# A change to a kernel

A Trainium2 kernel in raw Bass. Each change is traced through the code before it is run; then its result is given, and at the end why.

## The inputs

From the reference program:

~~~python
kernel_name = 'mk_decoder_preln_d2_seqx_r8_7e9d53'
~~~

The reference program's inputs, by name, type and shape:

~~~text
x: float32 [64, 64, 128]
ctx_1024: float32 [64, 64, 128]
L0_attn_log_Lam_real: float32 [64]
L0_attn_Lam_imag: float32 [64]
L0_attn_B_real: float32 [64, 128]
L0_attn_B_imag: float32 [64, 128]
L0_attn_C_real: float32 [128, 64]
L0_attn_C_imag: float32 [128, 64]
L0_attn_D: float32 [128]
L0_attn_log_dt: float32 [1]
L0_attn_W_out: float32 [128, 128]
L0_attn_b_out: float32 [128]
L0_ffn_centroids: float32 [8, 128]
L0_ffn_routing_bias: float32 [8]
L0_ffn_Wfc_r: float32 [8, 512, 128]
L0_ffn_Wproj_r: float32 [8, 128, 512]
L0_ffn_Wfc_sh: float32 [2, 512, 128]
L0_ffn_Wproj_sh: float32 [2, 128, 512]
L1_attn_Wq: float32 [512, 128]
L1_attn_Wk: float32 [512, 128]
L1_attn_Wv: float32 [1024, 128]
L1_attn_Wg: float32 [1024, 128]
L1_attn_Wo: float32 [128, 1024]
L1_attn_gn_weight: float32 [1024]
L1_attn_gn_bias: float32 [1024]
L1_xattn_wq: float32 [128, 128]
L1_xattn_bq: float32 [128]
L1_xattn_wk: float32 [128, 128]
L1_xattn_bk: float32 [128]
L1_xattn_wv: float32 [128, 128]
L1_xattn_bv: float32 [128]
L1_ffn_Wg: float32 [128, 8]
L1_ffn_bg: float32 [8]
L1_ffn_W1: float32 [8, 128, 512]
L1_ffn_b1: float32 [8, 512]
L1_ffn_W2: float32 [8, 512, 128]
L1_ffn_b2: float32 [8, 128]
~~~

## The kernel

This version passes the check below. Parts that the changes do not touch are left out, as marked.

~~~python
from contextlib import ExitStack
import math
import numpy as np
import concourse.bass as bass
from concourse import mybir
F32 = mybir.dt.float32
F32R = mybir.dt.float32r
I32 = mybir.dt.int32
ACT = mybir.ActivationFunctionType
ALU = mybir.AluOpType
AXIS = mybir.AxisListType
P = 128
D = 128
BATCH, SEQ = 64, 64
TOKENS = BATCH * SEQ
TILES = TOKENS // P
EPS = 1e-5
def need(eng, sem, value):
    if isinstance(value, int) and value <= 0:
        return
    eng.wait_ge(sem, value)
def skewed(eng, items, depth, step, unroll=2, peeled=1, between=None):
    for s in range(peeled * unroll):
        step(s // unroll, s % unroll)
    if between:
        between()
    with eng.Fori(peeled, items // unroll) as i:
        for k in range(unroll):
            step(i, k)
    for s in range(items, items + depth):
        step(s // unroll, s % unroll)
def live(m, items):
    return not isinstance(m, int) or 0 <= m < items
class Program:
# ... lines 35 to 40 left out
        self.X = self.sbuf("X", [P, TILES, D])
        self.stats = self.sbuf("stats", [P, TILES, 6])
        self.mean = self.sbuf("mean", [P, TILES])
        self.rstd = self.sbuf("rstd", [P, TILES])
        self.var = self.sbuf("var", [P, TILES])
        self.minus_half = self.sbuf("minus_half", [P, TILES])
        self.ident = self.sbuf("ident", [P, P])
# ... lines 48 to 54 left out
        before, self.indirect_count = self.indirect_count, self.indirect_count + 16 * TOP_K * GTILES * groups // 2
# ... lines 56 to 70 left out
    def banks(self, name, ctx):
        return [ctx.enter_context(self.nc.psum_tensor(f"{name}_bank{b}", [P, 512], F32)) for b in range(8)]
# ... lines 73 to 78 left out
        step = g.sem(f"{name}_ln_stat_step")
# ... lines 80 to 112 left out
GROUP = 4
# ... lines 114 to 123 left out
def ssm_tables(g, t):
    nc, dram = g.nc, g.dram
    with ExitStack() as ctx:
        def sb(name, shape, dt=F32):
            return g.sbuf(f"ssm_{name}", shape, dt, ctx)
# ... lines 129 to 140 left out
        step = g.sem("ssm_table_step")
# ... lines 142 to 145 left out
        with nc.Block() as block:
# ... lines 147 to 155 left out
            def _(act):
# ... lines 157 to 168 left out
                for dst, src in loads:
                    act.dma_start(dst, src).then_inc(loaded, 16)
# ... lines 171 to 174 left out
                nc.scalar.activation(mag[:], lam[:], ACT.Exp, scale=-1.0).then_inc(mag_ready, 1)
# ... lines 176 to 252 left out
def ssm_phase(g):
    nc = g.nc
    with ExitStack() as ctx:
        def sb(name, shape):
            return g.sbuf(f"ssm_{name}", shape, ctx=ctx)
# ... lines 258 to 264 left out
        xn = [sb(f"xn{k}", [P, GROUP, D]) for k in range(2)]
# ... lines 266 to 275 left out
        S = {k: g.sem(f"ssm_{k}") for k in names}
        batch = lambda ap: ap.rearrange("p (b t) -> p b t", t=SEQ)
        over = lambda ap: ap.unsqueeze(1).to_broadcast([P, GT // SEQ, SEQ])
        N = GROUPS
        with nc.Block() as block:
            @block.vector
            def _(dve):
                def layernorm(s):
# ... lines 284 to 286 left out
                    for j in range(GROUP):
                        i = GROUP * s + j
                        last = dve.tensor_scalar(xn[s % 2][:, j, :], g.X[:, i, :], g.mean[:, i:i + 1],
                                                 g.rstd[:, i:i + 1], ALU.subtract, ALU.mult)
                    last.then_inc(S["xn_ready"], 1)
                layernorm(0)
                for s in range(N + 2):
# ... lines 294 to 314 left out
                    if 0 <= m < N:
                        dve.wait_ge(S["out_in_psum"], m + 1)
                        dve.wait_ge(S["bias_added"], m + 1)
                        tiles = g.X[:, GROUP * m:GROUP * m + GROUP, :]
                        dve.tensor_tensor(tiles, bank_o[m % 2][:].rearrange("p (j d) -> p j d", d=D), tiles,
                                          ALU.add).then_inc(S["x_updated"], 1)
                        dve.wait_ge(S["x_updated"], m + 1)
                        for i in range(GROUP * m, GROUP * m + GROUP):
                            dve.bn_stats(g.stats[:, i, :], g.X[:, i, :])
            @block.gpsimd
            def _(pool):
                rest_of_rstd(g, pool, S["rstd_ready"])
                for s in range(N + 1):
# ... lines 328 to 333 left out
                    if s < N:
# ... lines 335 to 337 left out
                        tiles = g.X[:, GROUP * s:GROUP * s + GROUP, :]
                        pool.tensor_tensor(tiles, tiles, t["b_out"][:].unsqueeze(1).to_broadcast([P, GROUP, D]),
                                           ALU.add).then_inc(S["bias_added"], 1)
            @block.scalar
            def _(act):
                for s in range(N):
                    act.wait_ge(S["xnT_in_psum"], s + 1)
                    need(act, S["out_in_psum"], s - 2)
                    nc.scalar.activation(xnT[s % 3][:], bank_t[s % 2][:], ACT.Copy).then_inc(S["xnT_ready"], 1)
            @block.tensor
            def _(pe):
                def transpose(s):
                    pe.wait_ge(S["xn_ready"], s + 1)
                    need(pe, S["xnT_ready"], s - 1)
                    for j in range(GROUP):
                        last = pe.transpose(bank_t[s % 2][:, j * P:(j + 1) * P], xn[s % 2][:, j, :], g.ident[:])
                    last.then_inc(S["xnT_in_psum"], 1)
                transpose(0)
                for s in range(N + 2):
                    m = s - 2
                    if 0 <= m < N:
                        pe.wait_ge(S["z_cos_ready"], m + 1)
                        pe.wait_ge(S["z_sin_ready"], m + 1)
                        need(pe, S["x_updated"], m - 1)
                        for j in range(GROUP):
                            cols = slice(j * P, (j + 1) * P)
# ... lines 364 to 368 left out
                    if s < N:
                        pe.wait_ge(S["xnT_ready"], s + 1)
# ... lines 371 to 376 left out
HEADS, HEAD = 16, 8
QUAD = 4
QUADS = BATCH // QUAD
QKEYS = QUAD * SEQ
OCT = 8
OCTS = BATCH // OCT
OKEYS = OCT * SEQ
OTILES = OKEYS // P
class ContextProjection:
    def __init__(self, g, ctx):
        self.g = g
        self.ctxT = [g.sbuf(f"kv_ctxT{k}", [D, OCT, SEQ], ctx=ctx) for k in range(2)]
# ... lines 389 to 395 left out
    def sync(self, sp, between):
        dram = self.g.dram
        for dst, src in ((self.wk, "xa_wk"), (self.wv, "xa_wv"), (self.bk, "L1_xattn_bk")):
            sp.dma_start(dst[:], dram[src]).then_inc(self.weights, 16)
        def step(i, k):
            s = 2 * i + k
            need(sp, self.done, 2 * (s - 1))
            sp.dma_start(self.ctxT[k][:], dram["ctxT"][:, bass.ds(s * OCT, OCT), :]).then_inc(self.loaded[k], 16)
        skewed(sp, OCTS, 0, step, between=between)
    def tensor(self, pe, between):
        pe.wait_ge(self.weights, 48)
        def step(i, k):
            s = 4 * i + k
            octet, row = k // 2, k % 2 * QUAD
            pe.wait_ge(self.loaded[octet], 16 * (i + 1))
            need(pe, self.copied, s - 1)
            pe.matmul(self.bank_k[k % 2][:, 0:QKEYS], self.wk[:], self.ctxT[octet][:, row:row + QUAD, :],
                      start=True, stop=True)
            for b in range(QUAD):
                for half in range(2):
                    last = pe.matmul(self.bank_v[k % 2][64 * half:64 * half + 64, b, :],
                                     self.ctxT[octet][:, row + b, :], self.wv[:], start=True, stop=True)
            last.then_inc(self.done, 1)
        skewed(pe, QUADS, 0, step, 4, peeled=2, between=between)
    def scalar(self, act):
        act.wait_ge(self.weights, 48)
        g = self.g
        def step(i, k):
            s = 2 * i + k
            act.wait_ge(self.done, s + 1)
            g.nc.scalar.activation(g.kT[:, bass.ds(s * QKEYS, QKEYS)], self.bank_k[k][:, 0:QKEYS], ACT.Identity,
                                   bias=self.bk[:])
            g.nc.scalar.activation(g.v_twice[:, bass.ds(s * QUAD, QUAD), :], self.bank_v[k][:], ACT.Copy)\
                .then_inc(self.copied, 1)
        skewed(act, QUADS, 0, step)
def attention(g, name, projected):
    nc, dram, kT, v_twice = g.nc, g.dram, g.kT, g.v_twice
    with ExitStack() as ctx:
        def sb(n, shape):
            return g.sbuf(f"{name}_{n}", shape, ctx=ctx)
        if projected:
            wq, bq, bv = sb("wq", [D, D]), sb("bq", [D, 1]), sb("bv", [P, D])
            q = [sb(f"q{k}", [D, P]) for k in range(2)]
        else:
            v_rows = [sb(f"v_rows{k}", [P, OCT, D]) for k in range(2)]
# ... lines 441 to 460 stand in the diff
        S = {k: g.sem(f"{name}_{k}") for k in names}
        k_loaded = [g.sem(f"{name}_k_loaded{k}") for k in range(2)]
# ... lines 463 to 483 stand in the diff
            def _(sp):
                if projected:
                    for dst, src in ((wq[:], dram["xa_wq"]), (bq[:], dram["L1_xattn_bq"]),
                                     (bv[:], dram["L1_xattn_bv"].to_broadcast([P, D]))):
                        sp.dma_start(dst, src).then_inc(S["weights_loaded"], 16)
                def step(i, k):
                    j = 2 * i + k
                    if isinstance(j, int) and j == 1:
                        sp.wait_ge(S["second_cleared"], 1)
                    need(sp, S["scores_in_psum"], OTILES * (j - 1))
                    if not (isinstance(j, int) and j == 0):
                        for h in range(HEADS):
                            load_keys(sp, k, j, h)
                    if not projected:
                        need(sp, S["v_diag_ready"], j - 1)
                        for half in range(2):
                            sp.dma_start(v_rows[k][half * SEQ:(half + 1) * SEQ, :, :],
                                         dram["ctx"].rearrange("b t d -> t b d")[:, bass.ds(j * OCT, OCT), :])\
                                .then_inc(v_loaded[k], 16)
                skewed(sp, OCTS, 0, step)
            @block.gpsimd
            def _(pool):
                for k in range(2):
                    pool.memset(v_diag[k][:], 0.0).then_inc(S["v_cleared"], 1)
                pool.memset(ones[:], 1.0).then_inc(S["v_cleared"], 1)
                pool.wait_ge(S["v_cleared"], 3)
                for k in range(2):
                    for half in range(2):
                        pool.memset(v_diag[k][half * SEQ:(half + 1) * SEQ, :, :, half, HEAD:HEAD + 1], 1.0)\
                            .then_inc(S["ones_set"], 1)
                pool.wait_ge(S["ones_set"], 4)
                pool.memset(k_diag[1][:], 0.0).then_inc(S["second_cleared"], 1)
                pool.wait_ge(S["second_cleared"], 1)
                if projected:
                    pool.wait_ge(S["weights_loaded"], 48)
                def step(i, k):
                    j = 2 * i + k
# ... lines 521 to 528 stand in the diff
                        src = src.rearrange("p b (h c d) -> p b h c d", c=2, d=HEAD)[:, :, :, half, :]
# ... lines 530 to 567 stand in the diff
                        need(dve, S["shifted"], m - 1)
                        dve.tensor_reduce(top[b][:], bank_s[b][:], AXIS.X, ALU.max).then_inc(S["top_ready"], 1)
                        dve.wait_ge(S["top_ready"], m + 1)
                        need(dve, S["probT_in_psum"], m - 1)
                        dve.tensor_tensor(prob[b][:], bank_s[b][:],
                                          top[b][:].unsqueeze(2).to_broadcast([P, HEADS, SEQ]), ALU.subtract)\
                            .then_inc(S["shifted"], 1)
                    m = s - 5
                    if live(m, N):
                        dve.wait_ge(S["x_updated"], m + 1)
                        dve.bn_stats(g.stats[:, m, :], g.X[:, m, :])
                skewed(dve, N, 5, step, UNROLL)
            @block.scalar
# ... lines 581 to 588 stand in the diff
                        nc.scalar.activation(xnT[k % 2][:], bank_x[:, 0:P], ACT.Copy).then_inc(S["xnT_ready"], 1)
                    if projected and live(s, N):
                        act.wait_ge(S["q_in_psum"], s + 1)
                        need(act, S["scores_in_psum"], s - 1)
                        nc.scalar.activation(qT[k % 2][:], bank_x[:, P:2 * P], ACT.Identity, bias=bq[:])\
                            .then_inc(S["q_ready"], 1)
                    m = s - 2
                    if live(m, N):
                        act.wait_ge(S["probT_in_psum"], m + 1)
                        need(act, S["mixed_in_psum"], m - 1)
                        nc.scalar.activation(probT[k % 2][:], bank_t[:], ACT.Copy).then_inc(S["probT_ready"], 1)
                    m, b = s - 1, (k - 1) % 2
                    if live(m, N):
# ... lines 602 to 608 stand in the diff
                if projected:
# ... lines 610 to 631 stand in the diff
                        pe.matmul(bank_x[:, P:2 * P], wq[:], xnT[k % 2][:], start=True, stop=True)\
                            .then_inc(S["q_in_psum"], 1)
                    m, b = s - 2, (k - 2) % 2
                    if live(m, N):
                        pe.wait_ge(S["exp_ready"], m + 1)
                        need(pe, S["probT_ready"], m)
                        for hp in range(HEADS // 2):
                            last = pe.transpose(bank_t[:, hp, :],
                                                prob[b][:, 2 * hp:2 * hp + 2, :].rearrange("p h t -> p (h t)"),
                                                g.ident[:])
                        last.then_inc(S["probT_in_psum"], 1)
                    m, b = s - 3, (k - 3) % 2
                    if live(m, N):
                        octet = ((k - 3) // OTILES) % 2
                        pe.wait_ge(S["probT_ready"], m + 1)
                        pe.wait_ge(S["v_diag_ready"], 2 * i + (k - 3) // OTILES + 1)
                        need(pe, S["mixed_ready"], m)
                        for hp in range(HEADS // 2):
                            for row in range(2):
                                last = pe.matmul(
                                    bank_o[64 * row:64 * row + 64, 18 * hp:18 * hp + 18],
                                    probT[b][:, hp, 64 * row:64 * row + 64],
                                    v_diag[octet][:, 2 * ((k - 3) % OTILES) + row, hp, :, :].rearrange("p c d -> p (c d)"),
                                    start=True, stop=True)
                        last.then_inc(S["mixed_in_psum"], 1)
                skewed(pe, N, 3, step, UNROLL)
R_HEADS, R_KEY, R_VAL = 8, 64, 128
def retention_tables():
    freq = 1.0 / 10000.0 ** (np.arange(0, R_KEY, 2, dtype=np.float32) / np.float32(R_KEY))
    angle = (np.arange(P) % SEQ).astype(np.float32)[:, None] * freq[None, :].astype(np.float32)
    cos, sin = np.cos(angle.astype(np.float64)), np.sin(angle.astype(np.float64))
    gamma = 1.0 - np.exp2(-5.0 - np.arange(R_HEADS))
    rel = np.arange(SEQ)[None, :] - np.arange(SEQ)[:, None]
    decay = np.where(rel >= 0, gamma[:, None, None] ** np.maximum(rel, 0), 0.0) * R_KEY ** -0.5
    decay = np.tile(decay.transpose(1, 0, 2), (2, 1, 1))
    return (np.concatenate([cos, cos], 1).astype(np.float32), np.concatenate([-sin, sin], 1).astype(np.float32),
            decay.astype(np.float32))
def retention_phase(g):
    nc, dram = g.nc, g.dram
    with ExitStack() as ctx:
        def sb(n, shape):
            return g.sbuf(f"ret_{n}", shape, ctx=ctx)
        def ring(n, shape, size=2):
            return [sb(f"{n}{k}", shape) for k in range(size)]
        H, HP, W = R_HEADS, R_HEADS // 2, R_HEADS * R_VAL
        wqk, wv, wg = sb("wqk", [D, 1024]), sb("wv", [D, H, R_VAL]), sb("wg", [D, W])
        wo = sb("wo", [R_VAL, H, D])
        cos, sin, decay = sb("cos", [P, R_KEY]), sb("sin", [P, R_KEY]), sb("decay", [P, H, SEQ])
# ... lines 680 to 685 left out
        xn, xnT = ring("xn", [P, D]), ring("xnT", [D, P], 4)
        qk, turned = ring("qk", [P, 2, H, R_KEY]), ring("turned", [P, 2, H, R_KEY])
        q_diag, kT = ring("q_diag", [P, HP, 2, 2, SEQ]), ring("kT", [P, HP, P])
        v = ring("v", [P, H, R_VAL])
        s_diag = ring("s_diag", [P, H, 2, SEQ])
        square, normed = sb("square", [P, H, R_VAL]), ring("normed", [P, H, R_VAL])
        var, rstd = ring("var", [P, H]), ring("rstd", [P, H])
        minus_half = sb("minus_half", [P, H])
        gate, gated = ring("gate", [R_VAL, H, P]), ring("gated", [R_VAL, H, P])
        ps_qk, ps_vg, ps_t, ps_o = (ctx.enter_context(nc.psum_tensor(f"ret_ps{k}", [P, 1024], F32))
                                    for k in range(4))
        names = ("loaded", "cleared", "wv_step", "wv_ready", "xn_ready", "xnT_in_psum", "xnT_ready", "high_ready",
# ... lines 698 to 701 left out
                 "affine_dve", "affine_act", "gated_ready", "out_in_psum", "x_updated", "half_set", "all_rstd_ready")
        S = {k: g.sem(f"ret_{k}") for k in names}
        N, UNROLL = TILES, 4
        DVE_HEADS = H // 2
        heads = lambda ap: ap.rearrange("p (h c) -> p h c", c=R_VAL)
        def load(sp):
            for dst, src in ((wv, "ret_wv"), (wqk, "ret_wqk"), (cos, "ret_cos"), (sin, "ret_sin"),
                             (decay, "ret_decay"), (wg, "ret_wg"), (wo, "ret_wo"), (gn_w, "ret_gn_w"),
                             (gn_b, "ret_gn_b")):
                sp.dma_start(dst[:], dram[src]).then_inc(S["loaded"], 16)
        row_statistics(g, "ret", load, split=True)
        with nc.Block() as block:
            @block.gpsimd
            def _(pool):
# ... lines 716 to 722 left out
                def step(i, k):
                    s = UNROLL * i + k
                    m, b = s - 2, k % 2
                    if live(m, N):
                        pool.wait_ge(S["var_ready"], m + 1)
                        need(pool, S["normed_ready"], m - 1)
                        pool.tensor_tensor(rstd[b][:], var[b][:], minus_half[:], ALU.pow).then_inc(S["rstd_ready"], 1)
                    if live(s, N):
                        pool.wait_ge(S["turned_ready"], s + 1)
                        pool.tensor_tensor(qk[k % 2][:], qk[k % 2][:], turned[k % 2][:], ALU.add)\
                            .then_inc(S["qk_ready"], 1)
                skewed(pool, N, 2, step, UNROLL)
            @block.vector
            def _(dve):
                dve.wait_ge(S["loaded"], 16 * 9)
                dve.tensor_reduce(wv_mean[:], wv[:], AXIS.X, ALU.add).then_inc(S["wv_step"], 1)
# ... lines 739 to 741 left out
                dve.tensor_tensor(wv[:], wv[:], wv_mean[:].unsqueeze(2).to_broadcast([D, H, R_VAL]),
                                  ALU.subtract).then_inc(S["wv_ready"], 1)
                flat_wv = wv[:].rearrange("p h c -> p (h c)")
                for low, full, high, ready in ((wqk_low[:], wqk[:], wqk_high[:], S["wqk_high_ready"]),
                                               (wv_low[:], flat_wv, wv_high[:], S["wv_high_ready"])):
                    dve.wait_ge(ready, 1)
                    dve.tensor_tensor(low, full, high, ALU.subtract).then_inc(S["w_low_ready"], 1)
                dve.wait_ge(S["cleared"], 4)
                def step(i, k):
                    s = UNROLL * i + k
# ... lines 752 to 759 left out
                    if live(m, N):
                        dve.wait_ge(S["square_ready"], m + 1)
                        need(dve, S["rstd_ready"], m - 1)
                        dve.tensor_reduce(var[b][:], square[:], AXIS.X, ALU.add).then_inc(S["sum_ready"], 1)
# ... lines 764 to 767 left out
                    if live(m, N):
                        dve.wait_ge(S["qk_in_psum"], m + 1)
                        need(dve, S["qkT_in_psum"], m - 1)
                        src = ps_qk[:].rearrange("p (a e) -> p a e", e=R_KEY)
                        fold = lambda ap: ap.rearrange("p q h e -> p (q h) e")
                        dve.tensor_tensor(fold(qk[b][:]), src,
                                          cos[:].unsqueeze(1).to_broadcast([P, 2 * H, R_KEY]), ALU.mult)
                    m = s - 4
                    if live(m, N):
                        dve.wait_ge(S["out_in_psum"], m + 1)
                        dve.tensor_tensor(g.X[:, m, :], ps_vg[:, 0:D], g.X[:, m, :], ALU.add)\
                            .then_inc(S["x_updated"], 1)
# ... lines 780 to 794 left out
                    if live(m, N):
                        dve.wait_ge(S["scores_in_psum"], m + 1)
                        need(dve, S["mixed_in_psum"], m - 1)
                        for row in range(2):
                            rows = slice(64 * row, 64 * row + 64)
# ... lines 800 to 803 left out
                    if live(s, N):
                        need(dve, S["xnT_in_psum"], s - 1)
                        dve.tensor_scalar(xn[k % 2][:], g.X[:, s, :], g.mean[:, bass.ds(s, 1)],
                                          g.rstd[:, bass.ds(s, 1)], ALU.subtract, ALU.mult)\
                            .then_inc(S["xn_ready"], 1)
                    m = s - 4
                    if live(m, N):
                        dve.wait_ge(S["x_updated"], m + 1)
# ... lines 812 to 820 left out
                    if live(s, N):
                        dve.wait_ge(S["xnT_ready"], s + 1)
# ... lines 823 to 826 left out
                skewed(dve, N, 4, step, UNROLL, between=lambda: dve.wait_ge(S["all_rstd_ready"], 1))
            @block.scalar
            def _(act):
# ... lines 830 to 835 left out
                def step(i, k):
                    ahead, place = UNROLL * i + k, k
                    s, k = ahead - 1, (k - 1) % UNROLL
                    m = s - 2
                    if live(m, N):
                        act.wait_ge(S["mixed_in_psum"], m + 1)
                        need(act, S["sum_ready"], m)
                        nc.scalar.activation(square[:], heads(ps_o[:]), ACT.Square).then_inc(S["square_ready"], 1)
                    m, b = s - 1, (k - 1) % 2
                    if live(m, N):
                        act.wait_ge(S["qkT_in_psum"], m + 1)
                        need(act, S["scores_in_psum"], m - 1)
                        for half in range(2):
                            rows = slice(64 * half, 64 * half + 64)
# ... lines 850 to 855 left out
                    if live(s, N):
                        act.wait_ge(S["v_in_psum"], s + 1)
                        need(act, S["mixed_in_psum"], s - 1)
                        nc.scalar.activation(v[k % 2][:], heads(ps_vg[:]), ACT.Copy).then_inc(S["v_ready"], 1)
                    m, b = s - 2, k % 2
                    if live(m, N):
                        act.wait_ge(S["gate_in_psum"], m + 1)
                        need(act, S["gated_ready"], m - 1)
                        nc.scalar.activation(gate[b][:], heads(ps_vg[:]), ACT.Silu).then_inc(S["gate_ready"], 1)
                    if live(ahead, N):
                        act.wait_ge(S["xnT_in_psum"], ahead + 1)
                        need(act, S["v_in_psum"], ahead - 1)
                        nc.scalar.activation(x_high[place % 2][:], ps_qk[:, 0:P], ACT.Copy).then_inc(S["high_ready"], 1)
                        need(act, S["gate_in_psum"], ahead - 3)
                        nc.scalar.activation(xnT[place][:], ps_qk[:, 0:P], ACT.Copy).then_inc(S["xnT_ready"], 1)
                    if live(m, N):
                        act.wait_ge(S["normedT_in_psum"], m + 1)
                        need(act, S["out_in_psum"], m - 1)
                        for h in range(DVE_HEADS, H):
                            last = nc.scalar.activation(gated[b][:, h, :], ps_t[:, h * P:(h + 1) * P], ACT.Identity,
                                                        bias=gn_b[:, h:h + 1], scale=gn_w[:, h:h + 1])
# ... lines 877 to 879 left out
            def _(pe):
# ... lines 881 to 886 left out
                def step(i, k):
                    ahead, even = UNROLL * i + k, k % 2
# ... lines 889 to 955 left out
                    if live(ahead, N):
                        pe.wait_ge(S["xn_ready"], ahead + 1)
                        need(pe, S["turned_ready"], ahead)
                        pe.transpose(ps_qk[:, 0:P], xn[even][:], g.ident[:]).then_inc(S["xnT_in_psum"], 1)
# ... lines 960 to 970 left out
EXPERTS, FFN = 8, 512
FT = FFN // P
BIG = 1.0e38
TOP_K = 2
MOVED = 4
# ... lines 976 to 980 left out
def route(g, name, spec, f):
    nc, dram = g.nc, g.dram
    with ExitStack() as own:
        def sb(n, shape):
            return g.sbuf(f"{name}_{n}", shape, ctx=own)
        by_token = [P, TILES, EXPERTS]
        gate_w, gate_b = sb("gate_w", [D, EXPERTS]), sb("gate_b", [P, EXPERTS])
        rank, before, all_ones = sb("rank", [P, EXPERTS]), sb("before", [P, P]), sb("all_ones", [P, P])
        parts, N = spec["parts"], f["tiles"]
# ... lines 990 to 992 left out
        xn, xnT = [sb(f"xn_tile{k}", [P, D]) for k in range(4)], [sb(f"xnT{k}", [D, P]) for k in range(4)]
        zeros = sb("zeros", [P, 1024])
        logit, key, score, both = sb("logit", by_token), sb("key", by_token), sb("score", by_token), sb("both", by_token)
        first, second, place = sb("first", by_token), sb("second", by_token), sb("place", by_token)
        top, rec = sb("top", [P, TILES]), sb("rec", [P, TILES])
        ones_row, per_tile, running, over = (sb(k, by_expert) for k in ("ones_row", "per_tile", "running", "over"))
        earlier, count, tiles = sb("earlier", [P, V]), sb("count", [P, V]), sb("tiles", [P, V])
        tile_end, offset = sb("tile_end", [P, V]), sb("offset", [P, V])
        ended, owner = sb("ended", [1, N, EXPERTS]), sb("tile_owner", [1, N])
        bank_x = [own.enter_context(nc.psum_tensor(f"{name}_xT_psum{k}", [P, 512], F32)) for k in range(4)]
# ... lines 1003 to 1007 left out
        S = {k: g.sem(f"{name}_r_{k}") for k in names}
# ... lines 1009 to 1014 left out
        def load(sp):
            for dst, src in loads:
                sp.dma_start(dst, src).then_inc(S["loaded"], 16)
        row_statistics(g, name, load, split=True)
        with nc.Block() as block:
            @block.sync
            def _(sp):
                for dst, src in f["loads"]:
                    sp.dma_start(dst, src).then_inc(f["loaded"], 16)
# ... lines 1024 to 1031 left out
            def _(dve):
# ... lines 1033 to 1037 left out
                def xn_step(i, k):
                    s = 4 * i + k
                    if live(s, TILES):
                        need(dve, S["xnT_in_psum"], s - 3)
                        dve.tensor_scalar(xn[k][:], g.X[:, s, :], g.mean[:, bass.ds(s, 1)],
                                          g.rstd[:, bass.ds(s, 1)], ALU.subtract, ALU.mult)\
                            .then_inc(S["xn_ready"], 1)
                skewed(dve, TILES, 0, xn_step, 4, between=lambda: dve.wait_ge(S["rstd_ready"], 1))
                dve.wait_ge(S["loaded"], 16 * n_loads)
                dve.wait_ge(S["logits_in_psum"], TILES)
# ... lines 1048 to 1063 left out
                if spec["kind"] == "sigmoid":
# ... lines 1065 to 1070 left out
                    dve.tensor_tensor(f["pair"][:], f["pair"][:], top[:].unsqueeze(1).to_broadcast([P, TOP_K, TILES]),
                                      ALU.subtract).then_inc(S["exp_in"], 1)
                    dve.wait_ge(S["exp_out"], 2)
                else:
                    dve.tensor_tensor(place[:], logit[:], bc(top), ALU.subtract).then_inc(S["exp_in"], 1)
# ... lines 1076 to 1110 left out
                for part in range(parts):
                    rows = place[:, tiles_of(part), :]
# ... lines 1113 to 1136 left out
            def _(act):
                def step(i, k):
                    s = 4 * i + k
                    act.wait_ge(S["xnT_in_psum"], s + 1)
                    need(act, S["logits_in_psum"], s - 3)
                    nc.scalar.activation(xnT[k][:], bank_x[k][:, 0:P], ACT.Copy).then_inc(S["xnT_ready"], 1)
                    if spec["shared"]:
                        nc.scalar.activation(f["xnT"][:, bass.ds(s * P, P)], bank_x[k][:, 0:P], ACT.Copy)\
                            .then_inc(S["kept"], 1)
                skewed(act, TILES, 0, step, 4)
                if spec["kind"] == "sigmoid":
                    act.wait_ge(S["both_ready"], 1)
                    nc.scalar.activation(score[:], bank_l[:], ACT.Exp, scale=-1.0).then_inc(S["exp_out"], 1)
                    act.wait_ge(S["exp_in"], 1)
                    nc.scalar.activation(f["pair"][:], f["pair"][:], ACT.Exp).then_inc(S["exp_out"], 1)
                else:
                    act.wait_ge(S["exp_in"], 1)
                    nc.scalar.activation(score[:], place[:], ACT.Exp).then_inc(S["exp_out"], 1)
            @block.tensor
            def _(pe):
                pe.wait_ge(S["loaded"], 16 * n_loads)
                def step(i, k):
                    s = 4 * i + k
                    if live(s, TILES):
                        pe.wait_ge(S["xn_ready"], s + 1)
                        need(pe, S["kept"] if spec["shared"] else S["xnT_ready"], s - 3)
                        pe.transpose(bank_x[k][:, 0:P], xn[k][:], g.ident[:]).then_inc(S["xnT_in_psum"], 1)
                    m, b = s - 2, (k - 2) % 4
                    if live(m, TILES):
                        pe.wait_ge(S["xnT_ready"], m + 1)
                        pe.matmul(bank_l[:, m, :], xnT[b][:], gate_w[:], start=True, stop=True)\
                            .then_inc(S["logits_in_psum"], 1)
# ... lines 1169 to 1173 left out
class SharedExpert:
    def __init__(self, g, name, ctx, spec, f, e):
        self.g, self.spec, self.f, self.e = g, spec, f, e
        self.hidden = [g.sbuf(f"{name}_hidden{k}", [P, FT, GT], ctx=ctx) for k in range(2)]
        self.bank_h = [ctx.enter_context(g.nc.psum_tensor(f"{name}_hidden_psum{k}", [P, GT], F32)) for k in range(4)]
        self.bank_y = [ctx.enter_context(g.nc.psum_tensor(f"{name}_y_psum{k}", [P, 4, D], F32)) for k in range(2)]
# ... lines 1180 to 1183 left out
        def step(i, k):
            s = 2 * i + k
            if live(s, GROUPS):
                for j in range(FT):
                    need(pe, self.hidden_ready, FT * (s - 1) + j + 1)
                    pe.matmul(self.bank_h[j][:], f["w_up"][:, e, j * P:(j + 1) * P], f["xnT"][:, bass.ds(s * GT, GT)],
                              start=True, stop=True).then_inc(self.up_done, 1)
            m, b = s - 1, (k - 1) % 2
            if live(m, GROUPS):
                pe.wait_ge(self.hidden_ready, FT * (m + 1))
                need(pe, self.y_added, m - 1)
                for t in range(GTILES):
                    for j in range(FT):
                        last = pe.matmul(self.bank_y[b][:, t, :], self.hidden[b][:, j, t * P:(t + 1) * P],
                                         f["w_down"][:, e, j, :], start=(j == 0), stop=(j == FT - 1))
                last.then_inc(self.y_in_psum, 1)
        skewed(pe, GROUPS, 1, step, peeled=2)
    def scalar(self, act):
        def step(i, k):
            s = 2 * i + k
            for j in range(FT):
                act.wait_ge(self.up_done, FT * s + j + 1)
                need(act, self.y_in_psum, s - 1)
                self.g.nc.scalar.activation(self.hidden[k][:, j, :], self.bank_h[j][:], self.spec["gelu"])\
                    .then_inc(self.hidden_ready, 1)
        skewed(act, GROUPS, 0, step, peeled=2)
# ... lines 1210 to 1223 left out
class Scatter:
    def __init__(self, g, name, ctx, f, part):
# ... lines 1226 to 1230 left out
        self.xn = [g.sbuf(f"{name}_xn{k}", [P, GTILES, D], ctx=ctx) for k in range(2)]
        self.slots_ready, self.xn_ready = g.sem(f"{name}_slots_ready"), g.sem(f"{name}_xn_ready")
        self.scattered, self.base = g.indirect_transfers(self.groups)
    def gpsimd(self, pool):
        def step(i, k):
            s = 2 * i + k
            self.turn(pool, s, (self.xn_ready, GTILES * (s + 1)), (self.slots_ready, s + 1))
            for t in range(GTILES):
                for n in range(TOP_K):
                    pool.indirect_dma_start(
                        out=self.slots[:, :],
                        out_offset=bass.IndirectOffsetOnAxis(ap=self.group_slots[k][:, n, t:t + 1], axis=0),
                        in_=self.xn[k][:, t, :], in_offset=None).then_inc(self.scattered[k], 16)
# ... lines 1244 to 1251 left out
    def tile(self, dve, i, k, t):
        g, tile = self.g, self.first_tile + GTILES * (2 * i + k) + t
        dve.tensor_scalar(self.xn[k][:, t, :], g.X[:, tile, :], g.mean[:, bass.ds(tile, 1)],
                          g.rstd[:, bass.ds(tile, 1)], ALU.subtract, ALU.mult).then_inc(self.xn_ready, 1)
# ... lines 1256 to 1269 left out
        self.rows = [g.sbuf(f"{name}_rows{k}", [P, GTILES, TOP_K, D], ctx=ctx) for k in range(2)]
# ... lines 1271 to 1274 left out
        def step(i, k):
            s = 2 * i + k
            self.turn(pool, s, (self.added[1], GTILES * (s - 1)), (self.slots_ready, s + 1))
            for t in range(GTILES):
                for n in range(TOP_K):
                    pool.indirect_dma_start(
                        out=self.rows[k][:, t, n, :], out_offset=None, in_=self.slots[:, :],
                        in_offset=bass.IndirectOffsetOnAxis(ap=self.group_slots[k][:, n, t:t + 1], axis=0))\
                        .then_inc(self.gathered[k], 16)
# ... lines 1284 to 1291 left out
    def add(self, dve, i, k, t, n):
        tile = self.first_tile + GTILES * (2 * i + k) + t
        x = self.g.X[:, tile, :]
        dve.scalar_tensor_tensor(out=x, in0=self.rows[k][:, t, n, :], scalar=self.f[f"weight{n}"][:, bass.ds(tile, 1)],
                                 in1=x, op0=ALU.mult, op1=ALU.add).then_inc(self.added[n], 1)
# ... lines 1297 to 1312 left out
def dispatch(g, name, spec, f):
    with ExitStack() as ctx:
# ... lines 1315 to 1317 left out
        with g.nc.Block() as block:
# ... lines 1319 to 1325 left out
            def _(dve):
                def step(i, k):
                    s = 2 * i + k
                    if live(s, scatter.groups):
                        scatter.open_group(dve, i, k)
                        for t in range(GTILES):
                            scatter.tile(dve, i, k, t)
                        if spec["plus_xn"]:
                            dve.wait_ge(scatter.xn_ready, GTILES * (s + 1))
                            x = g.X[:, bass.ds(GTILES * s, GTILES), :]
                            dve.tensor_tensor(x, x, scatter.xn[k][:], ALU.add).then_inc(xn_added, 1)
                    m, b = s - 1, (k - 1) % 2
                    if shared and live(m, GROUPS):
                        dve.wait_ge(xn_added, m + 1)
                        shared.vector(dve, m, b)
# ... lines 1341 to 1367 left out
def run_experts(g, name, spec, f, part, transfers=None):
    nc = g.nc
    biased, N, E0 = spec["b_up"] is not None, f["tiles"], spec["shared"]
    with ExitStack() as ctx:
        other = transfers[0](g, f"{name}_other", ctx, f, transfers[1]) if transfers else None
        def sb(n, shape):
            return g.sbuf(f"{name}_{n}", shape, ctx=ctx)
# ... lines 1375 to 1380 left out
        def ps(n, shape):
            return [ctx.enter_context(nc.psum_tensor(f"{name}_{n}_psum{k}", shape, F32)) for k in range(2)]
        bank_x, bank_h, bank_t, bank_y = ps("x", [P, 512]), ps("h", [P, FFN]), ps("hT", [P, FT, P]), ps("yt", [P, 512])
        names = ("xT_in_psum", "high_ready", "low_ready", "up_done", "biased", "hidden_ready", "hT_in_psum", "hT_ready",
                 "y_in_psum", "y_ready")
        S = {k: g.sem(f"{name}_{k}") for k in names}
# ... lines 1387 to 1391 left out
        with nc.Block() as block:
            @block.sync
            def _(sp):
                def step(i, k):
                    s = 2 * i + k
                    if live(s, N // MOVED):
                        need(sp, S["xT_in_psum"], MOVED * (s - 1))
                        sp.dma_start(x_in[k][:], tiles(f["slots_x"][part])[:, bass.ds(MOVED * s, MOVED), :])\
                            .then_inc(x_loaded[k], 16)
                    m, b = s - 3, (k - 3) % 2
                    if live(m, N // MOVED):
                        sp.wait_ge(S["y_ready"], MOVED * (m + 1))
                        sp.dma_start(tiles(f["slots_y"][part])[:, bass.ds(MOVED * m, MOVED), :], y_out[b][:])\
                            .then_inc(stored[b], 16)
# ... lines 1406 to 1454 left out
            def _(act):
                def step(i, k):
                    s = 2 * i + k
                    if live(s, N):
                        act.wait_ge(S["xT_in_psum"], s + 1)
                        need(act, S["up_done"], s - 1)
                        nc.scalar.activation(x_high[k][:], bank_x[k][:, 0:P], ACT.Copy).then_inc(S["high_ready"], 1)
                    m, b = s - 1, (k - 1) % 2
                    if live(m, N):
                        act.wait_ge(h_read if biased else S["up_done"], m + 1)
                        need(act, S["hT_in_psum"], m - 1)
                        nc.scalar.activation(hidden[b][:], before_gelu[b][:] if biased else bank_h[b][:],
                                             spec["gelu"]).then_inc(S["hidden_ready"], 1)
                    m, b = s - 2, k
                    if live(m, N):
                        act.wait_ge(S["hT_in_psum"], m + 1)
                        need(act, S["y_in_psum"], m - 1)
                        nc.scalar.activation(hT[b][:], bank_t[b][:], ACT.Copy).then_inc(S["hT_ready"], 1)
                skewed(act, N, 2, step, peeled=2)
            @block.vector
            def _(dve):
                owners = Owners(g, mybir.EngineType.DVE, f, part)
                def step(i, k):
# ... lines 1478 to 1481 left out
                    if biased and live(m, N):
# ... lines 1483 to 1485 left out
                        dve.tensor_tensor(before_gelu[b][:].unsqueeze(1), bank_h[b][:].unsqueeze(1),
                                          f["b_up"][:, bass.ds(expert, 1), :], ALU.add).then_inc(S["biased"], 1)
# ... lines 1488 to 1493 left out
                    if live(m, N):
# ... lines 1495 to 1497 left out
                        turn, place = (k - 3) // MOVED, (k - 3) % MOVED
# ... lines 1499 to 1509 left out
def combine(g, name, spec, f, part):
    with ExitStack() as ctx:
        shared = SharedExpert(g, f"{name}_s1", ctx, spec, f, 1) if spec["shared"] else None
        gather = Gather(g, name, ctx, f, part)
        with g.nc.Block() as block:
# ... lines 1515 to 1517 left out
            if spec["last"]:
                @block.sync
                def _(sp):
                    def store(first, tiles):
                        sp.dma_start(g.out.rearrange("(i p) d -> p i d", p=P)[:, bass.ds(first, tiles), :],
                                     g.X[:, bass.ds(first, tiles), :]).then_inc(g.stored, 16)
                    store(0, gather.first_tile)
                    def step(i, k):
                        s = 2 * i + k
                        sp.wait_ge(gather.added[1], GTILES * (s + 1))
                        store(gather.first_tile + GTILES * s, GTILES)
# ... lines 1529 to 1668 left out
~~~

## The check

Each version is built for the chip and then run in the instruction-level simulator with its race detector on. The run must end, and the outputs must be finite and agree with the reference within bounds. A version can fail by a data race, a semaphore race, a deadlock, NaN or inf, wrong values, a read of memory that it has not written, or a refusal by the build. The simulator fills memory that was never written with NaN and refuses most reads of bytes that still belong to an earlier tile.

## Change 1, to the kernel above

~~~diff
--- before.py
+++ after.py
@@ -441,20 +441,21 @@
         xn = [sb(f"xn{k}", [P, D]) for k in range(2)]
         xnT = [sb(f"xnT{k}", [D, P]) for k in range(2)]
         qT = q if projected else xnT
-        k_diag = [sb(f"k_diag{k}", [D, HEADS, OCT, SEQ]) for k in range(2)]
+        k_diag = [sb(f"k_diag{k}", [D, HEADS // 2, OCT, SEQ]) for k in range(2)]
         v_diag = [sb(f"v_diag{k}", [P, OCT, HEADS // 2, 2, HEAD + 1]) for k in range(2)]
         top = [sb(f"top{k}", [P, HEADS]) for k in range(2)]
         prob = [sb(f"prob{k}", [P, HEADS, SEQ]) for k in range(2)]
         probT = [sb(f"probT{k}", [P, HEADS // 2, P]) for k in range(2)]
         ones = sb("ones", [P, OCT, HEADS // 2, HEAD])
         recip = sb("recip", [P, HEADS])
-        mixed = sb("mixed", [P, HEADS, HEAD])
+        mixed = [sb(f"mixed{k}", [P, HEADS, HEAD]) for k in range(2)]
+        shift = sb("shift", [P, TILES])
         bank_s = [ctx.enter_context(nc.psum_tensor(f"{name}_scores{k}", [P, HEADS, SEQ], F32)) for k in range(2)]
         bank_t = ctx.enter_context(nc.psum_tensor(f"{name}_probT_psum", [P, HEADS // 2, P], F32))
         bank_o = ctx.enter_context(nc.psum_tensor(f"{name}_mixed_psum", [P, 512], F32))
         bank_x = ctx.enter_context(nc.psum_tensor(f"{name}_xT_psum", [P, 512], F32))
-        names = ("weights_loaded", "first_cleared", "second_cleared", "v_cleared", "ones_set", "xn_ready",
-                 "xnT_in_psum", "xnT_ready", "q_in_psum",
+        names = ("weights_loaded", "first_cleared", "second_cleared", "v_cleared", "ones_set", "shift_ready",
+                 "xn_ready", "xnT_in_psum", "xnT_ready", "q_in_psum",
                  "q_ready", "scores_in_psum", "top_ready", "shifted", "exp_ready", "probT_in_psum",
                  "probT_ready", "mixed_in_psum", "recip_ready", "mixed_ready", "x_updated", "v_diag_ready",
                  "bias_added")
@@ -463,21 +464,22 @@
         v_loaded = [g.sem(f"{name}_v_loaded{k}") for k in range(2)]
         q_ready = S["q_ready"] if projected else S["xnT_ready"]
         N, UNROLL = TILES, 2 * OTILES
-        CLEARED = 4
+        CLEARED = 2
         def load_keys(sp, k, j, h):
             rows = slice(h * HEAD, (h + 1) * HEAD)
             if projected:
                 src = kT[rows, bass.ds(j * OKEYS, OKEYS)].rearrange("p (b t) -> p b t", t=SEQ)
             else:
                 src = dram["ctxT"][rows, bass.ds(j * OCT, OCT), :]
-            sp.dma_start(k_diag[k][rows, h, :, :], src).then_inc(k_loaded[k], 16)
+            sp.dma_start(k_diag[k][rows, h % 8, :, :], src).then_inc(k_loaded[k], 16)
         def clear_first(dve):
-            for h in range(0, HEADS, CLEARED):
+            for h in range(0, HEADS // 2, CLEARED):
                 dve.memset(k_diag[0][:, h:h + CLEARED, :, :], 0.0).then_inc(S["first_cleared"], 1)
         def load_first(sp):
-            for h in range(HEADS):
+            for h in range(HEADS // 2):
                 sp.wait_ge(S["first_cleared"], h // CLEARED + 1)
                 load_keys(sp, 0, 0, h)
+                load_keys(sp, 0, 0, h + 8)
         row_statistics(g, name, load_first, clear_first)
         with nc.Block() as block:
             @block.sync
@@ -521,8 +523,6 @@
                     need(pool, S["mixed_in_psum"], OTILES * (j - 1))
                     if not projected:
                         pool.wait_ge(v_loaded[k], 32 * (i + 1))
-                    else:
-                        need(pool, S["bias_added"], OTILES * j)
                     for half in range(2):
                         rows = slice(half * SEQ, (half + 1) * SEQ)
                         src = v_twice[rows, bass.ds(j * OCT, OCT), :] if projected else v_rows[k][rows, :, :]
@@ -530,38 +530,41 @@
                         last = pool.tensor_tensor(v_diag[k][rows, :, :, half, 0:HEAD], src,
                                                   ones[rows, :, :, :], ALU.mult)
                     last.then_inc(S["v_diag_ready"], 1)
+                def add(m, b):
                     if projected:
-                        pool.wait_ge(S["v_diag_ready"], j + 1)
-                        for m in [OTILES * j + t for t in range(OTILES)]:
-                            pool.wait_ge(S["xn_ready"], m + 1)
-                            pool.tensor_tensor(g.X[:, m, :], g.X[:, m, :], bv[:], ALU.add)\
-                                .then_inc(S["bias_added"], 1)
-                skewed(pool, OCTS, 0, step)
+                        pool.wait_ge(S["xn_ready"], m + 1)
+                        pool.tensor_tensor(g.X[:, m, :], g.X[:, m, :], bv[:], ALU.add)\
+                            .then_inc(S["bias_added"], 1)
+                        pool.wait_ge(S["bias_added"], m + 1)
+                    pool.wait_ge(S["mixed_ready"], m + 1)
+                    pool.tensor_tensor(g.X[:, m, :], g.X[:, m, :], mixed[b][:].rearrange("p h c -> p (h c)"),
+                                       ALU.add).then_inc(S["x_updated"], 1)
+                for j in range(OCTS + 2):
+                    before = j - 2
+                    if live(before, OCTS):
+                        pool.wait_ge(S["v_diag_ready"], min(j, OCTS))
+                        for t in range(OTILES):
+                            add(OTILES * before + t, t % 2)
+                    if live(j, OCTS):
+                        need(pool, S["x_updated"], OTILES * (j - 1))
+                        step(j // 2, j % 2)
             @block.vector
             def _(dve):
+                dve.scalar_tensor_tensor(out=shift[:], in0=g.mean[:], scalar=-1.0, in1=g.rstd[:],
+                                         op0=ALU.mult, op1=ALU.mult).then_inc(S["shift_ready"], 1)
                 def step(i, k):
                     s = UNROLL * i + k
-                    m = s - 5
+                    m, b = s - 5, (k - 5) % 2
                     if live(m, N):
                         dve.wait_ge(S["mixed_in_psum"], m + 1)
                         need(dve, S["mixed_ready"], m)
                         out = bank_o[:, 0:HEADS * (HEAD + 1)].rearrange("p (h c) -> p h c", c=HEAD + 1)
                         dve.reciprocal(recip[:], out[:, :, HEAD]).then_inc(S["recip_ready"], 1)
                         dve.wait_ge(S["recip_ready"], m + 1)
-                        need(dve, S["x_updated"], m)
-                        dve.tensor_tensor(mixed[:], out[:, :, 0:HEAD],
+                        need(dve, S["x_updated"], m - 1)
+                        dve.tensor_tensor(mixed[b][:], out[:, :, 0:HEAD],
                                           recip[:].unsqueeze(2).to_broadcast([P, HEADS, HEAD]), ALU.mult)\
                             .then_inc(S["mixed_ready"], 1)
-                        dve.wait_ge(S["mixed_ready"], m + 1)
-                        if projected:
-                            dve.wait_ge(S["bias_added"], m + 1)
-                        dve.tensor_tensor(g.X[:, m, :], g.X[:, m, :], mixed[:].rearrange("p h c -> p (h c)"),
-                                          ALU.add).then_inc(S["x_updated"], 1)
-                    if live(s, N):
-                        need(dve, S["xnT_in_psum"], s - 1)
-                        dve.tensor_scalar(xn[k % 2][:], g.X[:, s, :], g.mean[:, bass.ds(s, 1)],
-                                          g.rstd[:, bass.ds(s, 1)], ALU.subtract, ALU.mult)\
-                            .then_inc(S["xn_ready"], 1)
                     m, b = s - 2, (k - 2) % 2
                     if live(m, N):
                         dve.wait_ge(S["scores_in_psum"], m + 1)
@@ -581,8 +584,10 @@
             def _(act):
                 if projected:
                     act.wait_ge(S["weights_loaded"], 48)
+                act.wait_ge(S["shift_ready"], 1)
                 def step(i, k):
-                    s = UNROLL * i + k
+                    ahead, place = UNROLL * i + k, k
+                    s, k = ahead - 1, (k - 1) % UNROLL
                     if live(s, N):
                         act.wait_ge(S["xnT_in_psum"], s + 1)
                         need(act, S["q_in_psum"] if projected else S["scores_in_psum"], s - 1)
@@ -602,7 +607,12 @@
                         act.wait_ge(S["shifted"], m + 1)
                         nc.scalar.activation(prob[b][:], prob[b][:], ACT.Exp, scale=1.0 / math.sqrt(HEAD))\
                             .then_inc(S["exp_ready"], 1)
-                skewed(act, N, 2, step, UNROLL)
+                    if live(ahead, N):
+                        need(act, S["xnT_in_psum"], ahead - 1)
+                        nc.scalar.activation(xn[place % 2][:], g.X[:, ahead, :], ACT.Identity,
+                                             bias=shift[:, bass.ds(ahead, 1)], scale=g.rstd[:, bass.ds(ahead, 1)])\
+                            .then_inc(S["xn_ready"], 1)
+                skewed(act, N, 3, step, UNROLL)
             @block.tensor
             def _(pe):
                 pe.wait_ge(S["ones_set"], 4)
@@ -610,22 +620,23 @@
                     pe.wait_ge(S["weights_loaded"], 48)
                 def step(i, k):
                     s = UNROLL * i + k
-                    if live(s, N):
-                        pe.wait_ge(S["xn_ready"], s + 1)
-                        need(pe, q_ready, s)
-                        pe.transpose(bank_x[:, 0:P], xn[k % 2][:], g.ident[:]).then_inc(S["xnT_in_psum"], 1)
                     m, b = s - 1, (k - 1) % 2
                     if live(m, N):
                         octet = ((k - 1) // OTILES) % 2
                         pe.wait_ge(k_loaded[octet], 16 * HEADS * (i + (k - 1) // UNROLL + 1))
                         pe.wait_ge(q_ready, m + 1)
                         need(pe, S["shifted"], m - 1)
-                        for row in range(2):
-                            for half in range(2):
-                                heads = slice(8 * half, 8 * half + 8)
+                    if live(s, N):
+                        pe.wait_ge(S["xn_ready"], s + 1)
+                        pe.transpose(bank_x[:, 0:P], xn[k % 2][:], g.ident[:]).then_inc(S["xnT_in_psum"], 1)
+                    if live(m, N):
+                        for half in range(2):
+                            dims, heads = slice(64 * half, 64 * half + 64), slice(8 * half, 8 * half + 8)
+                            for row in range(2):
                                 last = pe.matmul(bank_s[b][64 * row:64 * row + 64, heads, :],
-                                                 qT[b][:, 64 * row:64 * row + 64],
-                                                 k_diag[octet][:, heads, 2 * ((k - 1) % OTILES) + row, :], start=True, stop=True)
+                                                 qT[b][dims, 64 * row:64 * row + 64],
+                                                 k_diag[octet][dims, :, 2 * ((k - 1) % OTILES) + row, :],
+                                                 start=True, stop=True)
                         last.then_inc(S["scores_in_psum"], 1)
                     if projected and live(s, N):
                         pe.wait_ge(S["xnT_ready"], s + 1)
~~~

### Trace

1. The hunks, in order.
 - Buffers: `k_diag` becomes [128, 8, 8, 64], half the old size. `mixed` becomes a ring of two, and `shift` [128, 32] and semaphore `shift_ready` are new.
 - Key loads: `CLEARED` 4 to 2, slot `h % 8`, and `load_first` loads h and h + 8.
 - GpSimd: the bias add leaves `step`. A new `add` does bias and residual, in a static loop over j = 0..9.
 - VectorE: computes `shift`, keeps `mixed[b]`, and loses the X add and the `xn` production.
 - ScalarE: skewed by one more step (depth 3), and now produces `xn`.
 - TensorE: the transpose moves behind the score waits. Scores are contracted over 64 rows, by `half`.

2. Constants: OTILES = 4, UNROLL = 8, N = 32, OCTS = 8. `skewed` peels s = 0..7, loops i = 1..3, then runs the tail.

3. Are all key blocks placed and cleared? `range(0, 8, 2)` gives four memsets of slots 0-1, 2-3, 4-5, 6-7, so `first_cleared` reaches 4. `load_first` waits for `h // 2 + 1`, which is 1 for h = 0 and 4 for h = 7, each covering slot h. Head h + 8 goes to the same slot but to rows 64 and above. Head 3 has rows 24-31 in slot 3, and head 11 has rows 88-95 in slot 3, so they are disjoint. The count is 16 DMAs, 256 on `k_loaded[0]`, matching `16 * HEADS * (i + ... + 1)` at its first value. `k_diag[1]` is zeroed whole before `second_cleared`, which sync awaits at j = 1. Later loads overwrite only the diagonal blocks, so the zeros stay.

4. Do the scores keep their value? For half 1, `dims` = 64..127 and `heads` = 8..15. The moving operand `k_diag[octet][dims, :, ...]` has slots 0..7 holding heads 8..15 on exactly those rows. The dropped rows contributed zero before. The shapes are lhsT [64, 64], rhs [64, 8, 64] and out [64, 8, 64], 512 columns, one bank. All 16 heads and both 64-partition rows are written before `top` reads them.

5. Can the two row tiles hit one PSUM bank? The Trainium skill's PSUM page says that writes from different row tiles into one bank × quadrant collide. `bank_s[b]` is [128, 1024] fp32, two banks. Half 0 writes columns 0..511 (first bank) and half 1 columns 512..1023 (second bank). Within a half the two `row` matmuls share a row tile and write separate quadrants. Every start is 0 or 64. Closed by `heads = ... slice(8 * half, 8 * half + 8)`.

6. `bank_x` after the move: the transpose of s used to have `need(pe, q_ready, s)`. Now the preceding block waits `q_ready >= m + 1`, which is s. At s = 0 there is nothing to wait for. Whenever s is live and positive, m = s - 1 is live. With `projected`, q of s - 1 read the same bank last. Without it, `xnT_ready` of s - 1 is the last read. Equivalent protection. The q matmul still awaits `xnT_ready >= s + 1`, so ScalarE is off the bank.

7. `shift`: `(mean * -1) * rstd` for all 32 columns, fp32 SBUF operands. ScalarE waits `shift_ready >= 1` before its first use. `Identity` gives `rstd*x - mean*rstd`, the same normalisation. The statistics come from the unsplit `row_statistics`, whose body is left out; the old first VectorE step read `g.rstd` at the same point in the block with no other wait. Pointer bias with pointer scale is a form that the ScalarE page allows, with [128,1] operands. The offset is register-held in the loop; the kernel already uses such offsets for an activation output, not for these pointers, so a small doubt about lowering remains.

8. ScalarE indices: at `ahead` = 0, s = -1 and nothing but `xn[0]` runs. At `ahead` = 8 (i = 1, k = 0), s = 7 and k = 7, so `xnT[1]` and `qT[1]`, right for tile 7. The probT copy is for m = 5, slot 1. The exp is for m = 6, `b = (7 - 1) % 2` = 0. In the tail, ahead = 32..34 gives probT m = 29..31, complete with depth 3. The `xn` ring: tile a reuses the slot of a - 2, and `xnT_in_psum >= a - 1` means that transpose is done.

9. `mixed` and X: VectorE writes `mixed[(k - 5) % 2]`, parity of m. GpSimd reads `t % 2` of tile 4*before + t, same parity. Reuse of the slot waits `x_updated >= m - 1`, so tile m - 2 was read. `recip` is guarded by `mixed_ready >= m`, and so is `bank_o` on TensorE. The bias add waits `xn_ready >= m + 1`, so ScalarE has read X of m. The second add waits `bias_added >= m + 1`, then `mixed_ready`. Without `projected`, `mixed_ready` of m follows exp, scores, transpose and `xn` of m, so the read is ordered too. `bn_stats` still waits `x_updated >= m + 1`.

10. Does the GpSimd octet order block anything? j = 0 and 1 fill both `v_diag` buffers. At j = 2, `v_diag_ready >= 2` holds, tiles 0..3 are added, then `step(1, 0)` fills octet 2 with `mixed_in_psum >= 4` already true. TensorE needs the third `v_diag` only at tile 8. At j = 5, tiles 12..15 are added, then octet 5 is built, needed from tile 20, while octet 4 (ready at j = 4) serves 16..19. At j = 8 and 9, `min(j, 8)` = 8, tiles 24..31 finish. For the unprojected form, octet j's `v_rows` load asks `scores_in_psum >= 4(j-1)` and `v_diag_ready >= j-1`, both from earlier work.

11. Could the four pipelines wait in a ring? Take VectorE step 13, waiting `x_updated >= 9` (tile 8). That needs mixed 8 from TensorE step 11, which needs:
 - `xn_ready` 12, ScalarE ahead = 11;
 - `shifted` 9, VectorE step 10;
 - exp 9, ScalarE ahead = 11, needing `shifted` 10 from VectorE step 11, whose scores 9 come from TensorE step 10;
 - `xnT_ready` 12, the first action of ScalarE ahead = 12, after the transpose of 11.
 
 ScalarE ahead = 11 itself wants probT 8 in PSUM, TensorE step 10, needing exp 8 from ahead = 10. Every arrow goes back to an earlier step. At start, the transpose in TensorE step 0 waits for `xn_ready` 1, which ahead = 0 gives.

12. The GpSimd adds touch only SBUF. The removed VectorE block took its `bias_added` and `mixed_ready` waits with it, and both are re-created on GpSimd. Space shrinks by about 32 KiB for `k_diag`, far above the growth of `mixed` and `shift`.

13. Weighing: no ordering gap or cycle was met. The riskiest new access is the half-array score matmul into `bank_s`, closed by the bank split through `heads`. Next comes the GpSimd write of X against the ScalarE read, closed by `pool.wait_ge(S["xn_ready"], m + 1)`. What remains is the lowering of register-offset pointers on ScalarE and small rounding changes before routing. The forecast is a pass.

Verdict before the run: it passes the check (chance of passing: 88 in 100).

### Result

The version passed the check. It also gave the right result on a Trainium2 chip.

## Why change 1 passed

A near version failed with a data race:

~~~text
RaceCondition: Serialization hazard (Pool instruction with Q7 core 0 reading SBUF partitions 64-79 then Pool instruction with Q7 core 4 reading SBUF partitions 64-79): the earlier instruction is Pool instruction #46 and engine Pool is only synchronized with Pool instructions through #44 when the current instruction issues; two Q7 cores both reading, or both writing, the same 16 SBUF partitions at the same time can corrupt data and hang the Pool engine (seen on trn2 hardware). Make the Pool engine wait for the earlier instruction's completion before it issues the current one.
Earlier instruction:
[cut]
~~~

From that version to this one:

~~~diff
--- before.py
+++ after.py
@@ -543,7 +543,9 @@
                     before = j - 2
                     if live(before, OCTS):
+                        pool.wait_ge(S["v_diag_ready"], min(j, OCTS))
                         for t in range(OTILES):
                             add(OTILES * before + t, t % 2)
                     if live(j, OCTS):
+                        need(pool, S["x_updated"], OTILES * (j - 1))
                         step(j // 2, j % 2)
             @block.vector
~~~

The easiest place to break was GpSimd. `step` works on `rows = slice(half * SEQ, (half + 1) * SEQ)`, so for `half` = 1 the operand starts at partition 64 and Q7 core 0 serves 64-79. An `add` on `g.X[:, m, :]` starts at 0, so core 4 serves 64-79. The deciding rule comes from the message: two cores must not both read, or both write, the same 16 partitions at once, so Pool must wait for the earlier instruction.

The near version lacked both added waits. Its message has core 0 reading 64-79 first, then core 4: likely the `half` = 1 multiply of `v_diag`, then the first full-height add. It does not name the lines. `pool.wait_ge(S["v_diag_ready"], min(j, OCTS))` prevents this: at j = 2 it waits for 2, the multiplies of both octets issued so far.

The opposite change of map, adds then `step`, is held by `need(pool, S["x_updated"], OTILES * (j - 1))`: 4 at j = 2, exactly the tiles added. No run shows that direction failing alone (not run).

The old kernel had `pool.wait_ge(S["v_diag_ready"], j + 1)` before its adds and `need(pool, S["bias_added"], OTILES * j)` before the multiplies. The change removes both and replaces them.

The trace in hindsight. The forecast was right. Steps 5, 9 and 11 carried it: banks, handoff of X, no ring of waits. The Pool core hazard was missed. Step 10 used `v_diag_ready >= 2` only for progress, and step 12 closed the adds with "touch only SBUF", without asking which core serves which partitions.

Step 11 is false in "Every arrow goes back to an earlier step": by its own list TensorE step 11 needs `xnT_ready` 12 from ScalarE ahead = 12. That copy is the first action there and needs TensorE's transpose of tile 11, already issued, so no ring forms.

Step 7 rested on the left-out `row_statistics` and doubted register-offset pointers on ScalarE; the build and chip run settle that doubt, and the rounding doubt for the tested inputs.

To carry over. When a change interleaves Pool instructions starting at partition 64 with Pool instructions starting at partition 0 that cover the same partitions, count the Q7 cores from each start partition and find a completion wait at every switch, in both directions.
